# Macaron block: half-step channel-mix FFN, causal rotary attention, half-step FFN

A Trainium2 kernel in raw Bass, and a series of changes to it. Each change is traced through the code, then its result is given.

The kernel normalizes the rows of `X`, applies a gated channel-mix FFN with a half-weight residual, runs causal rotary attention over eight iterations of four heads each, and applies the FFN again. Every engine has its own instruction stream, and counted semaphores order them. PE projects, scores, transposes the probabilities and multiplies by values. ACT takes exponentials and evacuates PSUM, DVE takes maxima, reciprocals and residual halves, Pool normalizes probabilities and finishes the rotation, and SP moves data. `schedule` lays out each iteration as units and blocks, so projections for the next iteration fill gaps in the current one and scores run one unit ahead of the blocks that use them.

## The inputs

The reference program's inputs, by name, type and shape:

~~~text
L0_attn_x: float32 [2, 1024, 128]
L0_attn_wq: float32 [1024, 128]
L0_attn_bq: float32 [1024]
L0_attn_wk: float32 [1024, 128]
L0_attn_bk: float32 [1024]
L0_attn_wv: float32 [1024, 128]
L0_attn_bv: float32 [1024]
L0_attn_wo: float32 [128, 1024]
L0_attn_bo: float32 [128]
L0_ffn_W_r: float32 [128, 128]
L0_ffn_W_k: float32 [128, 128]
L0_ffn_W_v: float32 [128, 128]
L0_ffn_mu_r: float32 [128]
L0_ffn_mu_k: float32 [128]
~~~

## The kernel

This version passes the check below.

~~~python
from contextlib import ExitStack
import numpy as np
import concourse.bass as bass
from concourse import mybir
ALU = mybir.AluOpType
ACT = mybir.ActivationFunctionType
F32 = mybir.dt.float32
F32R = mybir.dt.float32r
BF16 = mybir.dt.bfloat16
AX_X = mybir.AxisListType.X
P = 128
B, S, E = 2, 1024, 128
H, DK = 16, 64
TILES = B * S // P
CHUNK = 512
CHUNKS = B * S // CHUNK
PER_CHUNK = CHUNK // P
QUAD = 4
QUADS = H // QUAD
ITERS = B * QUADS
HALF = DK // 2
EPS = 1e-5
SCALE = 1.0 / 8.0
MASKED = -1e30
W_QK = 4 * P
W_V = QUAD * DK
W_ALL = W_QK + W_V
UNITS = 2 * QUAD
BLOCKS = [4, 8]
BLOCK0 = [sum(BLOCKS[v % 2] for v in range(u)) for u in range(UNITS + 1)]
ALL_BLOCKS = BLOCK0[UNITS]
TILE_LEN = [(t + 1) * P for t in range(8)]
P_OFF = [sum(TILE_LEN[4 * g + k] for k in range(4) if 4 * g + k < t) + (0 if g == 0 else sum(TILE_LEN[:4]))
         for t in range(8) for g in [t // 4]]
P_COLS = sum(TILE_LEN)
PROJ = 16
FILLS = PROJ + 2
PROJ_ORDER = [(0, 0), (0, 1), (0, 4), (0, 5), (0, 2), (0, 3), (0, 6), (0, 7),
              (1, 0), (1, 1), (1, 4), (1, 5), (1, 2), (1, 3), (1, 6), (1, 7)]
PROJ_AT = [(1, 1), (1, 4), (2, 0), (2, 1), (2, 2), (2, 3), (3, 1), (3, 4),
           (4, 0), (4, 1), (4, 2), (4, 3), (5, 0), (5, 2), (5, 4), (5, 6)]
OUT_AT = [(7, 4), (0, 1)]
SCORE_AT = [[0, 1, 2, 3], [0, 1, 2, 3]]
CONSUME, ROUND = 1, 3
def first_col(g, j):
    return max(0, j - 4 * g) * P
def at(i, ahead, per, rest):
    return i * per + (ahead * per + rest)
def schedule(units, last):
    steps = []
    for n, u in enumerate(units):
        ahead = 1 if n and u == 0 else 0
        nxt = (ahead + 1, 0) if u == UNITS - 1 else (ahead, u + 1)
        before = SCORE_AT[(u - 1) % 2]
        for j in range(BLOCKS[u % 2]):
            now = SCORE_AT[u % 2]
            ready = [(*nxt, k) for k in range(4) if now[k] == j - 1]
            if j == 0:
                ready = [(ahead, u, k) for k in range(4) if before[k] == BLOCKS[(u - 1) % 2] - 1]
            steps.append(dict(
                ahead=ahead, unit=u, j=j,
                score=(*nxt, now.index(j)) if j in now else None, ready=ready,
                fills=[] if last else [f for f, place in enumerate(PROJ_AT) if place == (u, j)],
                outs=[g for g in range(2) if OUT_AT[g] == (u, j) and (n or u)],
                consume=[], consume_out=[], round=[]))
            if last and u == UNITS - 1:
                steps[-1].update(score=None, ready=ready if j == 0 else [])
    for n, s in enumerate(steps):
        for f in s["fills"]:
            steps[n + CONSUME]["consume"].append(f)
            if PROJ_ORDER[f][1] in (1, 3):
                steps[n + ROUND]["round"].append(f)
        for g in s["outs"]:
            steps[n + CONSUME]["consume_out"].append(g)
    return steps
def pair_of(f):
    c, what = PROJ_ORDER[f]
    return 2 * c + what // 2
def macaron(nc, x_in, w_heads, b_heads, wo_t, bv_in, bo_in, rope_in, wr_t, wk_t, wv_t, mu_in, odd_in, out):
    ctx = ExitStack()
    with ctx:
        def sb(name, shape, dt=F32):
            return ctx.enter_context(nc.sbuf_tensor(name, shape, dt))
        def ps(name, shape):
            return ctx.enter_context(nc.psum_tensor(name, shape, F32))
        def sem(name):
            return ctx.enter_context(nc.semaphore(name))
        xn_dram = nc.dram_tensor("xn_scratch", (CHUNKS, P, CHUNK), F32).ap()
        X = sb("X", [P, TILES, E])
        ident = sb("ident", [P, P])
        ident_bf = sb("ident_bf", [P, P], BF16)
        mask_bf = sb("mask_bf", [P, P], BF16)
        ffn_w = sb("ffn_w", [P, 3, P])
        mu = sb("mu", [P, 2])
        odd = sb("odd", [P, CHUNKS])
        bn = sb("bn", [P, TILES, 6])
        mv = sb("mv", [P, TILES, 2])
        var_eps = sb("var_eps", [P, TILES])
        rstd = sb("rstd", [P, TILES])
        neg_half = sb("neg_half", [P, PER_CHUNK])
        eps = sb("eps", [P, PER_CHUNK])
        x_raw = sb("x_raw", [P, CHUNK])
        xs1 = sb("xs1", [P, CHUNK], F32R)
        xs2 = sb("xs2", [P, CHUNK], F32R)
        w_raw = sb("w_raw", [P, W_ALL])
        ws1 = sb("ws1", [P, W_ALL], F32R)
        ws2 = sb("ws2", [P, W_ALL], F32R)
        b_raw = sb("b_raw", [P, 4])
        b_sc = sb("b_sc", [P, 4])
        wo_s = sb("wo_s", [P, QUAD, E])
        rope = sb("rope", [P, 4, S])
        rt = sb("rt", [P, 4, CHUNK])
        parts = sb("parts", [P, 8, S], F32R)
        QS = sb("QS", [P, QUAD, 2, S], F32R)
        KS = sb("KS", [P, QUAD, S], F32R)
        V_next = sb("V_next", [P, QUAD, 8, P], F32R)
        V = sb("V", [P, QUAD, 8, P], F32R)
        probs = sb("probs", [P, P_COLS])
        p1 = sb("p1", [P, 2, CHUNK], F32R)
        p2 = sb("p2", [P, 2, CHUNK], F32R)
        OT = sb("OT", [P, QUAD, S])
        neg_max = sb("neg_max", [P, 8])
        row_sum = sb("row_sum", [P, 8])
        recip = sb("recip", [P, 8])
        XN = rt[:, :, :].rearrange("p a b -> p (a b)").rearrange("p (t e) -> p t e", e=E)
        PAD = CHUNK + 1
        flat_OT = OT[:, :, :].rearrange("p a b -> p (a b)")
        XT = flat_OT[:, 0:1 + CHUNKS * PAD]
        TMP = flat_OT[:, 2560:2560 + CHUNK]
        bias_row = flat_OT[:, 3200:3200 + E]
        wo_all = flat_OT[:, 2560:2560 + 8 * E]
        bv_col = flat_OT[:, 3600:3608]
        bv_wide = flat_OT[:, 3640:3640 + P]
        bo_row = flat_OT[0:1, 3800:3800 + E]
        one_row = flat_OT[0:1, 3930:3930 + P]
        XR = probs[:, 0:CHUNKS * CHUNK]
        XK = probs[:, CHUNKS * CHUNK:2 * CHUNKS * CHUNK]
        flat_rope = rope[:, :, :].rearrange("p a b -> p (a b)")
        KA = flat_rope[:, 0:CHUNKS * CHUNK]
        SG = flat_rope[:, CHUNKS * CHUNK:2 * CHUNKS * CHUNK]
        cbias = sb("cbias", [P, E])
        SC = ps("SC", [P, 2, S])
        TB = ps("TB", [P, 2, CHUNK])
        OM = ps("OM", [P, 2, CHUNK])
        SC4 = SC[:, :, :].rearrange("p a b -> p (a b)")
        OM2 = OM[:, :, :].rearrange("p a b -> p (a b)")
        TB2 = TB[:, :, :].rearrange("p a b -> p (a b)")
        s_x = [sem(f"s_x{c}") for c in range(CHUNKS)]; s_small = sem("s_small"); s_setup = sem("s_setup"); s_ident = sem("s_ident")
        s_bn = sem("s_bn"); s_mv = sem("s_mv"); s_eps = sem("s_eps"); s_rstd = sem("s_rstd")
        s_xn = sem("s_xn"); s_xnt = sem("s_xnt"); s_xt = sem("s_xt"); s_prev = sem("s_prev")
        s_diff = sem("s_diff"); s_mix = sem("s_mix"); s_k = sem("s_k"); s_r = sem("s_r")
        s_relu = sem("s_relu"); s_ka = sem("s_ka"); s_sg = sem("s_sg"); s_v = sem("s_v")
        s_half = sem("s_half"); s_ffn = sem("s_ffn")
        s_bias_in = sem("s_bias_in"); s_bvw = sem("s_bvw"); s_bias_ps = sem("s_bias_ps"); s_bias = sem("s_bias")
        s_biased = sem("s_biased")
        s_scratch = sem("s_scratch"); s_rope_in = sem("s_rope_in"); s_out = sem("s_out")
        s_w_raw = sem("s_w_raw"); s_x_raw = sem("s_x_raw"); s_wo = sem("s_wo")
        s_ws1 = sem("s_ws1"); s_ws2 = sem("s_ws2"); s_xs1 = sem("s_xs1"); s_xs2 = sem("s_xs2")
        s_fill = sem("s_fill"); s_misc = sem("s_misc")
        s_rope = sem("s_rope"); s_radd = sem("s_radd"); s_rnd = sem("s_rnd"); s_sub = sem("s_sub")
        s_v1 = sem("s_v1")
        s_stack = [sem(f"s_stack{h}") for h in range(QUAD)]
        s_vcopy = [sem(f"s_vcopy{h}") for h in range(QUAD)]
        s_scores = sem("s_scores"); s_max = sem("s_max"); s_probs = sem("s_probs")
        s_recip = sem("s_recip"); s_norm = sem("s_norm")
        s_pt = sem("s_pt"); s_p1 = sem("s_p1"); s_p2 = sem("s_p2"); s_av = sem("s_av"); s_ot = sem("s_ot")
        BODY = schedule([1, 2, 3, 4, 5, 6, 7, 0], False)
        HEAD = schedule([0], False)
        TAIL = schedule([1, 2, 3, 4, 5, 6, 7], True)
        def out_no(i, g, last):
            return at(i, 0, FILLS, PROJ + g + (0 if last else PROJ))
        def score_no(i, tile):
            ahead, u, k = tile
            return at(i, ahead, 4 * UNITS, 4 * u + k)
        def block_no(i, ahead, u, j):
            return at(i, ahead, ALL_BLOCKS, BLOCK0[u] + j)
        def probs_of(u, k):
            t = 4 * (u % 2) + k
            return slice(P_OFF[t], P_OFF[t] + TILE_LEN[t]), t
        block = ctx.enter_context(nc.Block())
        @block.sync
        def _(sp):
            x_view = x_in.rearrange("b (t p) e -> p (b t) e", p=P)
            for c in range(CHUNKS):
                sp.dma_start(X[:, 4 * c:4 * c + 4, :], x_view[:, 4 * c:4 * c + 4, :]).then_inc(s_x[c], 16)
            sp.dma_start(ffn_w[:, 0, :], wr_t).then_inc(s_small, 16)
            sp.dma_start(ffn_w[:, 1, :], wk_t).then_inc(s_small, 16)
            sp.dma_start(ffn_w[:, 2, :], wv_t).then_inc(s_small, 16)
            sp.dma_start(mu[:, :], mu_in).then_inc(s_small, 16)
            sp.dma_start(odd[:, :], odd_in).then_inc(s_small, 16)
            sp.dma_start(wo_all.rearrange("p (c e) -> p c e", e=E),
                         wo_t.rearrange("(c p) e -> p c e", p=P)).then_inc(s_bias_in, 16)
            sp.dma_start(bv_col, bv_in).then_inc(s_bias_in, 16)
            sp.dma_start(bo_row, bo_in).then_inc(s_bias_in, 16)
            def load_weights(i):
                sp.dma_start(w_raw[:, :], w_heads[bass.ds(i % QUADS, 1)].rearrange("a p n -> (a p) n")
                             ).then_inc(s_w_raw, 16)
                sp.dma_start(b_raw[:, :], b_heads[bass.ds(i % QUADS, 1)].rearrange("a p n -> (a p) n")
                             ).then_inc(s_w_raw, 16)
            def load_x(i, c):
                sp.dma_start(x_raw[:, :], xn_dram[bass.ds(2 * ((i % ITERS) // QUADS) + c, 1)]
                             .rearrange("a p n -> (a p) n")).then_inc(s_x_raw, 16)
            def load_wo(i):
                for r in range(2):
                    sp.dma_start(wo_s[r * DK:(r + 1) * DK, :, :],
                                 wo_t.rearrange("(q h d) e -> q d h e", q=QUADS, h=QUAD)
                                 [bass.ds(i % QUADS, 1)].rearrange("a d h e -> (a d) h e")).then_inc(s_wo, 16)
            def stack(h):
                rows = slice(HALF * h, HALF * (h + 1))
                for strip, part in enumerate((0, 1, 0, 1)):
                    for half in range(2):
                        sp.dma_start(QS[HALF * strip:HALF * (strip + 1), h, half, :].bitcast(F32),
                                     parts[rows, part + 2 * half, :].bitcast(F32)).then_inc(s_stack[h], 16)
                for strip in range(4):
                    sp.dma_start(KS[HALF * strip:HALF * (strip + 1), h, :].bitcast(F32),
                                 parts[rows, 4 + strip, :].bitcast(F32)).then_inc(s_stack[h], 16)
            load_weights(0)
            for c in range(CHUNKS):
                sp.wait_ge(s_xt, CHUNKS + c + 1)
                sp.dma_start(xn_dram[c], XT[:, 1 + PAD * c + 1:1 + PAD * (c + 1)]).then_inc(s_scratch, 16)
            sp.wait_ge(s_ffn, CHUNKS)
            sp.dma_start(rope[:, :, :], rope_in).then_inc(s_rope_in, 16)
            sp.wait_ge(s_scratch, 16 * CHUNKS)
            load_x(0, 0)
            sp.wait_ge(s_xs2, 1)
            load_x(0, 1)
            sp.wait_ge(s_sub, 8)
            for h in range(QUAD):
                stack(h)
            sp.wait_ge(s_misc, PROJ)
            for h in range(QUAD):
                sp.dma_start(V[:, h, :, :].bitcast(F32), V_next[:, h, :, :].bitcast(F32)).then_inc(s_vcopy[h], 16)
            sp.wait_ge(s_ws2, 4)
            load_weights(1)
            sp.wait_ge(s_xs2, 2)
            load_x(1, 0)
            with sp.Fori(0, ITERS - 1) as i:
                sp.wait_ge(s_fill, i * FILLS + PROJ)
                sp.nop(nofuse=True)
                load_wo(i)
                sp.wait_ge(s_xs2, i * 2 + 3)
                sp.nop(nofuse=True)
                load_x(i + 1, 1)
                for h in range(QUAD):
                    if h == 0:
                        sp.wait_ge(s_sub, i * 8 + 16)
                        sp.nop(nofuse=True)
                        sp.wait_ge(s_misc, i * FILLS + 2 * PROJ)
                        sp.nop(nofuse=True)
                    sp.wait_ge(s_scores, i * 32 + 8 * h + 8)
                    sp.nop(nofuse=True)
                    stack(h)
                    sp.wait_ge(s_av, i * ALL_BLOCKS + BLOCK0[2 * h + 2])
                    sp.nop(nofuse=True)
                    sp.dma_start(V[:, h, :, :].bitcast(F32), V_next[:, h, :, :].bitcast(F32)).then_inc(s_vcopy[h], 16)
                sp.wait_ge(s_ws2, i * 4 + 8)
                sp.nop(nofuse=True)
                load_weights(i + 2)
                sp.wait_ge(s_xs2, i * 2 + 4)
                sp.nop(nofuse=True)
                load_x(i + 2, 0)
            sp.wait_ge(s_fill, (ITERS - 1) * FILLS + PROJ)
            load_wo(ITERS - 1)
            out_view = out.rearrange("b (t p) e -> p (b t) e", p=P)
            for c in range(CHUNKS):
                sp.wait_ge(s_ffn, CHUNKS + c + 1)
                sp.dma_start(out_view[:, 4 * c:4 * c + 4, :], X[:, 4 * c:4 * c + 4, :]).then_inc(s_out, 16)
            sp.wait_ge(s_out, 16 * CHUNKS)
        @block.gpsimd
        def _(pool):
            pool.memset(ident[:, :], 0.0).then_inc(s_setup, 1)
            pool.memset(mask_bf[:, :], 0.0).then_inc(s_setup, 1)
            pool.memset(neg_half[:, :], -0.5).then_inc(s_setup, 1)
            pool.memset(eps[:, :], EPS).then_inc(s_setup, 1)
            pool.memset(XT[:, 0:1], 0.0).then_inc(s_setup, 1)
            pool.memset(one_row, 1.0).then_inc(s_setup, 1)
            pool.wait_ge(s_setup, 6)
            pool.affine_select(out=ident[:, :], in_=ident[:, :], compare_op=ALU.not_equal, fill=1.0, base=0,
                               pattern=[[-1, P]], channel_multiplier=1).then_inc(s_setup, 1)
            pool.affine_select(out=mask_bf[:, :], in_=mask_bf[:, :], compare_op=ALU.is_ge, fill=MASKED, base=0,
                               pattern=[[-1, P]], channel_multiplier=1).then_inc(s_setup, 1)
            pool.wait_ge(s_setup, 8)
            pool.tensor_copy(ident_bf[:, :], ident[:, :]).then_inc(s_ident, 1)
            def norm_scale(n):
                with pool.Fori(0, CHUNKS) as c:
                    pool.wait_ge(s_mv, c * 4 + 16 * n + 4)
                    pool.nop(nofuse=True)
                    pool.tensor_tensor(var_eps[:, bass.ds(c * 4, 4)], mv[:, bass.ds(c * 4, 4), 1], eps[:, :],
                                       ALU.add).then_inc(s_eps, 1)
                    pool.wait_ge(s_eps, c + 4 * n + 1)
                    pool.nop(nofuse=True)
                    pool.tensor_tensor(rstd[:, bass.ds(c * 4, 4)], var_eps[:, bass.ds(c * 4, 4)],
                                       neg_half[:, :], ALU.pow).then_inc(s_rstd, 1)
            def token_shift(n, f):
                pool.wait_ge(s_small, 16 * 5)
                with pool.Fori(0, CHUNKS) as c:
                    pool.wait_ge(s_xt, c + 4 * n + 1)
                    pool.nop(nofuse=True)
                    pool.tensor_tensor(XT[:, bass.ds(c * PAD + 1, 1)], XT[:, bass.ds(c * PAD, 1)],
                                       odd[:, bass.ds(c, 1)], ALU.mult).then_inc(s_prev, 1)
                    pool.wait_ge(s_prev, c + 4 * f + 1)
                    pool.nop(nofuse=True)
                    pool.tensor_tensor(XR[:, bass.ds(c * CHUNK, CHUNK)], XT[:, bass.ds(c * PAD + 2, CHUNK)],
                                       XT[:, bass.ds(c * PAD + 1, CHUNK)], ALU.subtract).then_inc(s_diff, 1)
            norm_scale(0)
            token_shift(0, 0)
            norm_scale(1)
            pool.wait_ge(s_bias, 1)
            with pool.Fori(0, TILES) as t:
                pool.wait_ge(s_xn, t + TILES + 1)
                pool.nop(nofuse=True)
                pool.tensor_tensor(X[:, bass.ds(t, 1), :].rearrange("p a e -> p (a e)"),
                                   X[:, bass.ds(t, 1), :].rearrange("p a e -> p (a e)"),
                                   cbias[:, :], ALU.add).then_inc(s_biased, 1)
            def rotate_add(i, ahead, f, number):
                pool.wait_ge(s_rope, at(i, ahead, 8, 2 * pair_of(f) + 2))
                pool.wait_ge(s_misc, number + 1)
                pool.tensor_tensor(rt[:, 0, :], rt[:, 0, :], rt[:, 3, :], ALU.add).then_inc(s_radd, 1)
                pool.tensor_tensor(rt[:, 2, :], rt[:, 2, :], rt[:, 1, :], ALU.add).then_inc(s_radd, 1)
            def rotate_rest(i, ahead, f):
                c, what = PROJ_ORDER[f]
                base, cols = 4 * (what // 2), slice(c * CHUNK, (c + 1) * CHUNK)
                pool.wait_ge(s_rnd, at(i, ahead, 8, 2 * pair_of(f) + 2))
                for half in range(2):
                    pool.tensor_tensor(parts[:, base + 2 + half, cols], rt[:, 2 * half, :],
                                       parts[:, base + half, cols].bitcast(F32), ALU.subtract).then_inc(s_sub, 1)
            def normalize(i, tile):
                cols, slot = probs_of(*tile[1:])
                pool.wait_ge(s_recip, score_no(i, tile) + 1)
                pool.nop(nofuse=True)
                pool.tensor_scalar(probs[:, cols], probs[:, cols], recip[:, slot:slot + 1], 1.0,
                                   ALU.mult, ALU.mult).then_inc(s_norm, 1)
            def pool_run(i, steps):
                for s in steps:
                    for tile in s["ready"]:
                        normalize(i, tile)
                    for f in s["consume"]:
                        if PROJ_ORDER[f][1] in (1, 3):
                            rotate_add(i, 1, f, at(i, 0, FILLS, PROJ + f))
                    for f in s["round"]:
                        rotate_rest(i, 1, f)
            for f in range(PROJ):
                if PROJ_ORDER[f][1] in (1, 3):
                    rotate_add(0, 0, f, f)
                    rotate_rest(0, 0, f)
            for k in range(4):
                normalize(0, (0, 0, k))
            pool_run(0, HEAD)
            with pool.Fori(0, ITERS - 1) as i:
                pool_run(i, BODY)
            pool_run(ITERS - 1, TAIL)
            norm_scale(2)
            token_shift(2, 1)
        @block.scalar
        def _(act):
            def transposed(n):
                with act.Fori(0, CHUNKS) as c:
                    act.wait_ge(s_xnt, c + 4 * n + 1)
                    act.nop(nofuse=True)
                    act.activation(XT[:, bass.ds(c * PAD + 2, CHUNK)], SC4[:, bass.ds(c * CHUNK, CHUNK)],
                                   ACT.Copy).then_inc(s_xt, 1)
            def gates(f):
                with act.Fori(0, CHUNKS) as c:
                    act.wait_ge(s_k, c + 4 * f + 1)
                    act.nop(nofuse=True)
                    act.activation(KA[:, bass.ds(c * CHUNK, CHUNK)], TB2[:, bass.ds((c % 2) * CHUNK, CHUNK)],
                                   ACT.Relu).then_inc(s_relu, 1)
                    act.wait_ge(s_relu, c + 4 * f + 1)
                    act.nop(nofuse=True)
                    act.activation(KA[:, bass.ds(c * CHUNK, CHUNK)], KA[:, bass.ds(c * CHUNK, CHUNK)],
                                   ACT.Square).then_inc(s_ka, 1)
                    act.wait_ge(s_r, c + 4 * f + 1)
                    act.nop(nofuse=True)
                    act.activation(SG[:, bass.ds(c * CHUNK, CHUNK)], SC4[:, bass.ds(c * CHUNK, CHUNK)],
                                   ACT.Sigmoid).then_inc(s_sg, 1)
            transposed(0)
            gates(0)
            transposed(1)
            def split_weights(i, ahead):
                act.wait_ge(s_w_raw, at(i, ahead, 32, 32))
                act.activation(ws1[:, 0:2 * P], w_raw[:, 0:2 * P], ACT.Copy, scale=SCALE).then_inc(s_ws1, 1)
                act.activation(ws1[:, 2 * P:], w_raw[:, 2 * P:], ACT.Copy).then_inc(s_ws1, 1)
            def split_x(i, ahead, c):
                act.wait_ge(s_x_raw, at(i, ahead, 32, 16 * c + 16))
                act.activation(xs1[:, :], x_raw[:, :], ACT.Copy).then_inc(s_xs1, 1)
            def value_head(i, ahead, f, number):
                c, what = PROJ_ORDER[f]
                act.wait_ge(s_fill, number + 1)
                act.activation(V_next[:, :, 4 * c + what - 4, 0:DK],
                               OM[:, 1, 0:W_V].rearrange("p (h d) -> p h d", h=QUAD), ACT.Copy).then_inc(s_v1, 1)
            def rotate_round(i, ahead, f):
                c, what = PROJ_ORDER[f]
                for half in range(2):
                    act.wait_ge(s_radd, at(i, ahead, 8, 2 * pair_of(f) + half + 1))
                    act.activation(parts[:, 4 * (what // 2) + half, c * CHUNK:(c + 1) * CHUNK], rt[:, 2 * half, :],
                                   ACT.Copy).then_inc(s_rnd, 1)
            def exponentials(i, tile):
                cols, slot = probs_of(*tile[1:])
                n = score_no(i, tile)
                act.wait_ge(s_max, n + 1)
                act.activation(probs[:, cols], SC[:, tile[2] % 2, 0:TILE_LEN[slot]], ACT.Exp,
                               bias=neg_max[:, slot:slot + 1], accum_out=row_sum[:, slot:slot + 1]
                               ).then_inc(s_probs, 1)
            def act_run(i, steps, first=False, last=False):
                for s in steps:
                    ahead, u, j = s["ahead"], s["unit"], s["j"]
                    m = block_no(i, ahead, u, j)
                    slot, cols = (BLOCK0[u] + j) % 2, slice(first_col(u % 2, j), CHUNK)
                    act.wait_ge(s_pt, m + 1)
                    if not first or j >= 2:
                        act.wait_ge(s_av, m - 1)
                    act.activation(p1[:, slot, cols], TB[:, slot, cols], ACT.Copy).then_inc(s_p1, 1)
                    if s["score"]:
                        if s["score"][2] == 0 and not first:
                            act.wait_ge(s_pt, block_no(i, ahead, u, 0))
                        exponentials(i, s["score"])
                    if j == 0 and not first:
                        evacuate(i, ahead, u)
                    for f in s["consume"]:
                        if PROJ_ORDER[f][1] >= 4:
                            value_head(i, 1, f, at(i, 0, FILLS, PROJ + f))
                        if f == 7:
                            act.wait_ge(s_fill, at(i, 0, FILLS, PROJ + 8))
                            split_x(i, 1, 1)
                    for f in s["round"]:
                        if f == 1:
                            for h in range(QUAD):
                                act.wait_ge(s_stack[h], at(i, 0, 192, 192))
                        rotate_round(i, 1, f)
                    if (u, j) == (1, 0) and not last:
                        act.wait_ge(s_fill, at(i, 0, FILLS, PROJ))
                        split_weights(i, 1)
                        split_x(i, 1, 0)
                        for h in range(QUAD):
                            act.wait_ge(s_vcopy[h], at(i, 0, 16, 16))
            def evacuate(i, ahead, u):
                h, g = ((u - 1) % UNITS) // 2, (u - 1) % 2
                act.wait_ge(s_av, block_no(i, ahead, u, 0))
                act.activation(OT[:, h, g * CHUNK:(g + 1) * CHUNK], OM[:, 0, :], ACT.Copy).then_inc(s_ot, 1)
            split_weights(0, 0)
            split_x(0, 0, 0)
            for f in range(PROJ):
                if PROJ_ORDER[f][1] >= 4:
                    value_head(0, 0, f, f)
                if PROJ_ORDER[f][1] in (1, 3):
                    rotate_round(0, 0, f)
                if f == 7:
                    act.wait_ge(s_fill, 8)
                    split_x(0, 0, 1)
            for k in range(4):
                exponentials(0, (0, 0, k))
            act_run(0, HEAD, first=True)
            with act.Fori(0, ITERS - 1) as i:
                act_run(i, BODY)
            act_run(ITERS - 1, TAIL, last=True)
            evacuate(ITERS - 1, 1, 0)
            transposed(2)
            gates(1)
        @block.vector
        def _(dve):
            def norm_input(n, ready):
                for t in range(TILES):
                    if t % PER_CHUNK == 0:
                        ready(t // PER_CHUNK)
                    dve.bn_stats(bn[:, t, :], X[:, t, :]).then_inc(s_bn, 1)
                    if t:
                        dve.wait_ge(s_bn, TILES * n + t)
                        dve.bn_aggr(mv[:, t - 1, :], bn[:, t - 1, :]).then_inc(s_mv, 1)
                dve.wait_ge(s_bn, TILES * n + TILES)
                dve.bn_aggr(mv[:, TILES - 1, :], bn[:, TILES - 1, :]).then_inc(s_mv, 1)
                with dve.Fori(0, CHUNKS) as c:
                    dve.wait_ge(s_rstd, c + 4 * n + 1)
                    for t in range(PER_CHUNK):
                        tile = bass.ds(c * 4 + t, 1)
                        dve.tensor_scalar(XN[:, tile, :].rearrange("p a e -> p (a e)"),
                                          X[:, tile, :].rearrange("p a e -> p (a e)"),
                                          mv[:, tile, 0], rstd[:, tile],
                                          ALU.subtract, ALU.mult).then_inc(s_xn, 1)
            def mix(f):
                with dve.Fori(0, CHUNKS) as c:
                    dve.wait_ge(s_diff, c + 4 * f + 1)
                    here = bass.ds(c * CHUNK, CHUNK)
                    prev = XT[:, bass.ds(c * PAD + 1, CHUNK)]
                    dve.scalar_tensor_tensor(out=XK[:, here], in0=XR[:, here], scalar=mu[:, 1:2], in1=prev,
                                             op0=ALU.mult, op1=ALU.add).then_inc(s_mix, 1)
                    dve.scalar_tensor_tensor(out=XR[:, here], in0=XR[:, here], scalar=mu[:, 0:1], in1=prev,
                                             op0=ALU.mult, op1=ALU.add).then_inc(s_mix, 1)
            def combine(f):
                for c in range(CHUNKS):
                    dve.wait_ge(s_v, 4 * f + c + 1)
                    dve.wait_ge(s_sg, 4 * f + c + 1)
                    if c:
                        dve.wait_ge(s_ffn, 4 * f + c)
                    dve.scalar_tensor_tensor(out=TMP, in0=OM[:, c % 2, :], scalar=0.5,
                                             in1=SG[:, c * CHUNK:(c + 1) * CHUNK], op0=ALU.mult,
                                             op1=ALU.mult).then_inc(s_half, 1)
                    dve.wait_ge(s_half, 4 * f + c + 1)
                    x = X[:, c * 4:c * 4 + 4, :].rearrange("p t e -> p (t e)")
                    dve.tensor_tensor(x, x, TMP, ALU.add).then_inc(s_ffn, 1)
            norm_input(0, lambda c: dve.wait_ge(s_x[c], 16))
            dve.wait_ge(s_bias_ps, 1)
            dve.tensor_copy(cbias[:, :], OM[:, 1, 0:E]).then_inc(s_bias, 1)
            mix(0)
            combine(0)
            norm_input(1, lambda c: dve.wait_ge(s_ffn, c + 1))
            def split_weights(i, ahead):
                dve.wait_ge(s_ws1, at(i, ahead, 2, 2))
                dve.scalar_tensor_tensor(out=ws2[:, 0:2 * P], in0=w_raw[:, 0:2 * P], scalar=SCALE,
                                         in1=ws1[:, 0:2 * P].bitcast(F32), op0=ALU.mult,
                                         op1=ALU.subtract).then_inc(s_ws2, 1)
                dve.tensor_tensor(ws2[:, 2 * P:], w_raw[:, 2 * P:], ws1[:, 2 * P:].bitcast(F32),
                                  ALU.subtract).then_inc(s_ws2, 1)
                dve.tensor_scalar(b_sc[:, 0:2], b_raw[:, 0:2], SCALE, None, ALU.mult).then_inc(s_ws2, 1)
                dve.tensor_copy(b_sc[:, 2:4], b_raw[:, 2:4]).then_inc(s_ws2, 1)
                dve.wait_ge(s_ws2, at(i, ahead, 4, 4))
            def split_x(i, ahead, c):
                dve.wait_ge(s_xs1, at(i, ahead, 2, c + 1))
                dve.tensor_tensor(xs2[:, :], x_raw[:, :], xs1[:, :].bitcast(F32), ALU.subtract).then_inc(s_xs2, 1)
            def rotate(i, ahead, f, number):
                c, what = PROJ_ORDER[f]
                cols = slice(c * CHUNK, (c + 1) * CHUNK)
                dve.wait_ge(s_fill, number + 1)
                if what % 2 == 0 and not (isinstance(i, int) and ahead == 0 and pair_of(f) == 0):
                    dve.wait_ge(s_sub, at(i, ahead, 8, 2 * pair_of(f)))
                for table in (0, 1):
                    product = dve.scalar_tensor_tensor(
                        out=rt[:, 2 * (what % 2) + table, :], in0=OM[:, 1, :], scalar=b_sc[:, what:what + 1],
                        in1=rope[:, [[0, 1], [2, 3]][what % 2][table], cols], op0=ALU.add, op1=ALU.mult)
                    product.then_inc(s_rope if table == 0 else s_misc, 1)
            def value_rest(i, ahead, f, number):
                c, what = PROJ_ORDER[f]
                dve.wait_ge(s_v1, at(i, ahead, 8, 4 * c + what - 4 + 1))
                dve.tensor_tensor(V_next[:, :, 4 * c + what - 4, DK:P],
                                  OM[:, 1, 0:W_V].rearrange("p (h d) -> p h d", h=QUAD),
                                  V_next[:, :, 4 * c + what - 4, 0:DK].bitcast(F32),
                                  ALU.subtract).then_inc(s_misc, 1)
            def maximum(i, tile):
                slot = probs_of(*tile[1:])[1]
                dve.wait_ge(s_scores, score_no(i, tile) + 1)
                dve.tensor_reduce(neg_max[:, slot:slot + 1], SC[:, tile[2] % 2, 0:TILE_LEN[slot]], AX_X, ALU.max,
                                  negate=True).then_inc(s_max, 1)
            def reciprocal(i, tile):
                slot = probs_of(*tile[1:])[1]
                dve.wait_ge(s_probs, score_no(i, tile) + 1)
                dve.reciprocal(recip[:, slot:slot + 1], row_sum[:, slot:slot + 1]).then_inc(s_recip, 1)
            def add_output(i, g, number):
                x = X[:, bass.ds((i // QUADS) * 8 + 4 * g, 4), :].rearrange("p t e -> p (t e)")
                dve.wait_ge(s_fill, number + 1)
                dve.tensor_tensor(x, OM[:, 1, :], x, ALU.add).then_inc(s_misc, 1)
            def dve_run(i, steps, first=False, last=False):
                for s in steps:
                    ahead, u, j = s["ahead"], s["unit"], s["j"]
                    m = block_no(i, ahead, u, j)
                    cols, slot = slice(first_col(u % 2, j), CHUNK), (BLOCK0[u] + j) % 2
                    if j == 0:
                        for tile in s["ready"]:
                            reciprocal(i, tile)
                    dve.wait_ge(s_p1, m + 1)
                    if not first or j >= 2:
                        dve.wait_ge(s_av, m - 1)
                    dve.tensor_tensor(p2[:, slot, cols], TB[:, slot, cols],
                                      p1[:, slot, cols].bitcast(F32),
                                      ALU.subtract).then_inc(s_p2, 1)
                    for tile in s["ready"] if j else []:
                        reciprocal(i, tile)
                    if s["score"]:
                        maximum(i, s["score"])
                    for f in s["consume"]:
                        number = at(i, 0, FILLS, PROJ + f)
                        (rotate if PROJ_ORDER[f][1] < 4 else value_rest)(i, 1, f, number)
                        if f == 7:
                            split_x(i, 1, 1)
                    for g in s["consume_out"]:
                        add_output(i, g, out_no(i, g, last))
                    if (u, j) == (1, 0) and not last:
                        split_weights(i, 1)
                        split_x(i, 1, 0)
            dve.wait_ge(s_rope_in, 16)
            split_weights(0, 0)
            split_x(0, 0, 0)
            for f in range(PROJ):
                (rotate if PROJ_ORDER[f][1] < 4 else value_rest)(0, 0, f, f)
                if f == 7:
                    split_x(0, 0, 1)
            for k in range(4):
                maximum(0, (0, 0, k))
                reciprocal(0, (0, 0, k))
            dve_run(0, HEAD, first=True)
            dve.wait_ge(s_biased, TILES)
            with dve.Fori(0, ITERS - 1) as i:
                dve_run(i, BODY)
            dve_run(ITERS - 1, TAIL, last=True)
            add_output(ITERS - 1, 1, out_no(ITERS - 1, 1, True))
            norm_input(2, lambda c: dve.wait_ge(s_misc, PROJ + FILLS * (ITERS - 1) + 2))
            mix(1)
            combine(1)
        @block.tensor
        def _(pe):
            def transpose_input(n):
                for t in range(TILES):
                    pe.wait_ge(s_xn, TILES * n + t + 1)
                    done = pe.transpose(SC4[:, t * P:(t + 1) * P], XN[:, t, :], ident[:, :])
                    if t % PER_CHUNK == PER_CHUNK - 1:
                        done.then_inc(s_xnt, 1)
            def ffn(f):
                def keys_gates(c):
                    here = slice(c * CHUNK, (c + 1) * CHUNK)
                    pe.wait_ge(s_mix, 8 * f + 2 * c + 2)
                    if c >= 2:
                        pe.wait_ge(s_relu, 4 * f + c - 1)
                    pe.matmul(TB[:, c % 2, :], ffn_w[:, 1, :], XK[:, here], start=True, stop=True).then_inc(s_k, 1)
                    for t in range(PER_CHUNK):
                        tile = slice(c * CHUNK + t * P, c * CHUNK + (t + 1) * P)
                        done = pe.matmul(SC4[:, tile], XR[:, tile], ffn_w[:, 0, :], start=True, stop=True)
                    done.then_inc(s_r, 1)
                def values(c):
                    pe.wait_ge(s_ka, 4 * f + c + 1)
                    if c >= 2:
                        pe.wait_ge(s_half, 4 * f + c - 1)
                    for t in range(PER_CHUNK):
                        done = pe.matmul(OM[:, c % 2, t * P:(t + 1) * P],
                                         KA[:, c * CHUNK + t * P:c * CHUNK + (t + 1) * P], ffn_w[:, 2, :],
                                         start=True, stop=True)
                    done.then_inc(s_v, 1)
                keys_gates(0)
                for c in range(1, CHUNKS):
                    keys_gates(c)
                    values(c - 1)
                values(CHUNKS - 1)
            pe.wait_ge(s_ident, 1)
            pe.wait_ge(s_bias_in, 16 * 3)
            for c in range(8):
                pe.matmul(OM[:, 1, 0:E], bv_col[:, c:c + 1].to_broadcast([P, P]), wo_all[:, c * E:(c + 1) * E],
                          start=(c == 0), stop=False)
            pe.matmul(OM[:, 1, 0:E], one_row, bo_row, start=False, stop=True).then_inc(s_bias_ps, 1)
            transpose_input(0)
            pe.wait_ge(s_small, 16 * 5)
            pe.wait_ge(s_bias, 1)
            ffn(0)
            transpose_input(1)
            def project(i, ahead, f, number):
                c, what = PROJ_ORDER[f]
                if not (isinstance(number, int) and number == 0):
                    pe.wait_ge(s_misc, number)
                pe.wait_ge(s_ws2, at(i, ahead, 4, 4))
                pe.wait_ge(s_xs2, at(i, ahead, 2, c + 1))
                for n, (w, x) in enumerate(((ws1, xs1), (ws1, xs2), (ws2, xs1))):
                    if what < 4:
                        done = pe.matmul(OM[:, 1, :], w[:, what * P:(what + 1) * P], x[:, :],
                                         start=(n == 0), stop=(n == 2))
                    else:
                        done = pe.matmul(OM[:, 1, 0:W_V], x[:, (what - 4) * P:(what - 3) * P], w[:, W_QK:],
                                         start=(n == 0), stop=(n == 2))
                done.then_inc(s_fill, 1)
            def scores(i, tile):
                ahead, u, k = tile
                h, t = u // 2, 4 * (u % 2) + k
                n = score_no(i, tile)
                if k == 0:
                    pe.wait_ge(s_stack[h], at(i, ahead, 192, 192))
                if not (isinstance(n, int) and n < 2):
                    pe.wait_ge(s_probs, n - 1)
                for half in range(2):
                    for c0 in range(0, TILE_LEN[t], CHUNK):
                        c1 = min(c0 + CHUNK, TILE_LEN[t])
                        pe.matmul(SC[:, k % 2, c0:c1], QS[:, h, half, t * P:(t + 1) * P], KS[:, h, c0:c1],
                                  start=(half == 0), stop=(half == 1 and c1 < TILE_LEN[t]))
                pe.matmul(SC[:, k % 2, t * P:(t + 1) * P], ident_bf[:, :], mask_bf[:, :],
                          start=False, stop=True).then_inc(s_scores, 1)
            def transposes(i, ahead, u, j, first):
                m = block_no(i, ahead, u, j)
                if j == 0:
                    pe.wait_ge(s_norm, at(i, ahead, 4 * UNITS, 4 * u + 4))
                if not first or j >= 2:
                    pe.wait_ge(s_p2, m - 1)
                for k in range(first_col(u % 2, j) // P, 4):
                    off = probs_of(u, k)[0].start + j * P
                    done = pe.transpose(TB[:, (BLOCK0[u] + j) % 2, k * P:(k + 1) * P], probs[:, off:off + P],
                                        ident[:, :])
                done.then_inc(s_pt, 1)
            def values(i, ahead, u, j, first=False):
                h, g, m = u // 2, u % 2, block_no(i, ahead, u, j)
                cols = slice(first_col(g, j), CHUNK)
                pe.wait_ge(s_p2, m + 1)
                if j == 0:
                    pe.wait_ge(s_vcopy[h], at(i, ahead, 16, 16))
                    if not first:
                        pe.wait_ge(s_ot, at(i, ahead, UNITS, u))
                pe.matmul(OM[:, 0, cols], V[:, h, j, :], p1[:, (BLOCK0[u] + j) % 2, cols],
                          start=(j == 0), stop=False)
                pe.matmul(OM[:, 0, cols], V[:, h, j, :], p2[:, (BLOCK0[u] + j) % 2, cols],
                          start=False, stop=(j == BLOCKS[g] - 1)).then_inc(s_av, 1)
            def project_out(i, g, number):
                pe.wait_ge(s_misc, number)
                pe.wait_ge(s_wo, at(i, 0, 32, 32))
                pe.wait_ge(s_ot, at(i, 0, UNITS, UNITS - 1 + g))
                for t in range(4):
                    for h in range(QUAD):
                        done = pe.matmul(OM[:, 1, t * P:(t + 1) * P],
                                         OT[:, h, (4 * g + t) * P:(4 * g + t + 1) * P], wo_s[:, h, :],
                                         start=(h == 0), stop=(h == QUAD - 1))
                done.then_inc(s_fill, 1)
            def pe_run(i, steps, first=False, last=False):
                for s in steps:
                    ahead, u, j = s["ahead"], s["unit"], s["j"]
                    transposes(i, ahead, u, j, first)
                    if s["score"]:
                        scores(i, s["score"])
                    if j:
                        values(i, ahead, u, j - 1, first)
                    elif not first:
                        v = (u - 1) % UNITS
                        values(i, ahead - (u == 0), v, BLOCKS[v % 2] - 1)
                    for f in s["fills"]:
                        project(i, 1, f, at(i, 0, FILLS, PROJ + f))
                    for g in s["outs"]:
                        project_out(i, g, out_no(i, g, last))
            for f in range(PROJ):
                project(0, 0, f, f)
            for k in range(4):
                scores(0, (0, 0, k))
            pe_run(0, HEAD, first=True)
            with pe.Fori(0, ITERS - 1) as i:
                pe_run(i, BODY)
            pe_run(ITERS - 1, TAIL, last=True)
            values(ITERS - 1, 0, UNITS - 1, BLOCKS[1] - 1)
            project_out(ITERS - 1, 1, out_no(ITERS - 1, 1, True))
            transpose_input(2)
            ffn(1)
def rotary_tables():
    theta = np.float32(10000.0) ** (np.arange(0, DK, 2, dtype=np.float32) / np.float32(DK))
    freqs = np.arange(S, dtype=np.float32)[:, None] * (np.float32(1.0) / theta)[None, :]
    emb = np.concatenate([freqs, freqs], axis=-1).T
    even, odd = np.tile(emb[0::2], (QUAD, 1)), np.tile(emb[1::2], (QUAD, 1))
    return np.stack([np.cos(even), np.sin(odd), np.cos(odd), -np.sin(even)], axis=1).astype(np.float32)
def kernel(**inputs):
    import concourse.bacc as bacc
    from concourse.bass_utils import run_bass_kernel_spmd
    a = {k: np.asarray(v) for k, v in inputs.items()}
    def halves(w):
        w = w.reshape(QUADS, QUAD, HALF, 2, -1).transpose(0, 3, 1, 2, 4)
        return w.reshape(QUADS, 2, P, -1)
    qk = np.concatenate([halves(a["L0_attn_wq"]), halves(a["L0_attn_wk"])], axis=1)
    qk = qk.transpose(0, 3, 1, 2).reshape(QUADS, E, W_QK)
    wv = a["L0_attn_wv"].reshape(QUADS, W_V, E).transpose(0, 2, 1)
    biases = np.concatenate([halves(a["L0_attn_bq"]), halves(a["L0_attn_bk"])], axis=1)[..., 0]
    odd = np.zeros((P, CHUNKS), np.float32)
    odd[:, 1::2] = 1.0
    arrays = {
        "x": a["L0_attn_x"],
        "w_heads": np.concatenate([qk, wv], axis=2),
        "b_heads": biases.transpose(0, 2, 1),
        "wo_t": a["L0_attn_wo"].T,
        "bv": a["L0_attn_bv"].reshape(8, P).T,
        "bo": a["L0_attn_bo"].reshape(1, E),
        "rope": rotary_tables(),
        "wr_t": a["L0_ffn_W_r"].T,
        "wk_t": a["L0_ffn_W_k"].T,
        "wv_t": a["L0_ffn_W_v"].T,
        "mu": np.stack([a["L0_ffn_mu_r"], a["L0_ffn_mu_k"]], axis=1),
        "odd": odd,
    }
    arrays = {k: np.ascontiguousarray(v) for k, v in arrays.items()}
    nc = bacc.Bacc("TRN2", target_bir_lowering=False, num_devices=1)
    aps = [nc.dram_tensor("in_" + k, v.shape, F32, kind="ExternalInput").ap() for k, v in arrays.items()]
    out = nc.dram_tensor("y", (B, S, E), F32, kind="ExternalOutput").ap()
    macaron(nc, *aps, out)
    result = run_bass_kernel_spmd(nc, [{"in_" + k: v for k, v in arrays.items()}], core_ids=[0])
    return result.results[0]["y"]
~~~

## The check

Each version is built for the chip and then run in the instruction-level simulator with its race detector on. The run must end, and the outputs must be finite and agree with the reference within bounds. A version can fail by a data race (a PSUM bank conflict among them), a semaphore race, a deadlock, NaN or inf, wrong values, a read of memory that it has not written, or a refusal by the build. The simulator fills memory that was never written with NaN and refuses most reads of bytes that still belong to an earlier tile.

## Change 1, to the kernel above

~~~diff
--- before.py
+++ after.py
@@ -486,16 +486,15 @@
                     dve.scalar_tensor_tensor(out=XR[:, here], in0=XR[:, here], scalar=mu[:, 0:1], in1=prev,
                                              op0=ALU.mult, op1=ALU.add).then_inc(s_mix, 1)
             def combine(f):
-                for c in range(CHUNKS):
-                    dve.wait_ge(s_v, 4 * f + c + 1)
-                    dve.wait_ge(s_sg, 4 * f + c + 1)
-                    if c:
-                        dve.wait_ge(s_ffn, 4 * f + c)
-                    dve.scalar_tensor_tensor(out=TMP, in0=OM[:, c % 2, :], scalar=0.5,
-                                             in1=SG[:, c * CHUNK:(c + 1) * CHUNK], op0=ALU.mult,
+                with dve.Fori(0, CHUNKS) as c:
+                    dve.wait_ge(s_v, c + 4 * f + 1)
+                    dve.wait_ge(s_sg, c + 4 * f + 1)
+                    dve.wait_ge(s_ffn, c + 4 * f)
+                    dve.scalar_tensor_tensor(out=TMP, in0=OM2[:, bass.ds((c % 2) * CHUNK, CHUNK)], scalar=0.5,
+                                             in1=SG[:, bass.ds(c * CHUNK, CHUNK)], op0=ALU.mult,
                                              op1=ALU.mult).then_inc(s_half, 1)
-                    dve.wait_ge(s_half, 4 * f + c + 1)
-                    x = X[:, c * 4:c * 4 + 4, :].rearrange("p t e -> p (t e)")
+                    dve.wait_ge(s_half, c + 4 * f + 1)
+                    x = X[:, bass.ds(c * 4, 4), :].rearrange("p t e -> p (t e)")
                     dve.tensor_tensor(x, x, TMP, ALU.add).then_inc(s_ffn, 1)
             norm_input(0, lambda c: dve.wait_ge(s_x[c], 16))
             dve.wait_ge(s_bias_ps, 1)
@@ -552,16 +551,13 @@
                     ahead, u, j = s["ahead"], s["unit"], s["j"]
                     m = block_no(i, ahead, u, j)
                     cols, slot = slice(first_col(u % 2, j), CHUNK), (BLOCK0[u] + j) % 2
-                    if j == 0:
-                        for tile in s["ready"]:
-                            reciprocal(i, tile)
                     dve.wait_ge(s_p1, m + 1)
                     if not first or j >= 2:
                         dve.wait_ge(s_av, m - 1)
                     dve.tensor_tensor(p2[:, slot, cols], TB[:, slot, cols],
                                       p1[:, slot, cols].bitcast(F32),
                                       ALU.subtract).then_inc(s_p2, 1)
-                    for tile in s["ready"] if j else []:
+                    for tile in s["ready"]:
                         reciprocal(i, tile)
                     if s["score"]:
                         maximum(i, s["score"])
~~~

The change rolls `combine` into a `dve.Fori` loop with register-indexed slices, and in `dve_run` issues every ready `reciprocal` after the `p2` subtraction, at `j == 0` too. Two things are to be checked: whether the `s_recip` counts behind the `s_norm` wait in `transposes` can arrive before `dve_run` waits on `s_p1`, and whether the rolled `s_ffn` wait orders each reuse of `TMP`.

For unit 1 at `j == 0`, `schedule` lists one tile in `ready`, (0, 1, 3), whose `score_no` is 4 + 3 = 7. The prologue issues four reciprocals and `HEAD` issues three, at `j` = 1, 2 and 3. So `s_recip` and `s_norm` both stand at 7 when `BODY` begins. The eighth `reciprocal` now lies behind `dve.wait_ge(s_p1, m + 1)` with m = 4, which asks for 5 where `HEAD` has supplied 4.

The fifth `s_p1` is ACT's, behind its wait for `s_pt` at 5. The fifth `s_pt` is PE's, and `transposes` first waits for `s_norm` at 4 * 1 + 4 = 8. The eighth `s_norm` is Pool's, and `normalize` waits for `s_recip` at 8. That count comes from the `reciprocal` DVE cannot reach.

In `combine`, each add that reads `TMP` raises `s_ffn` once, and trip c waits for c + 4 * f, so add c - 1 has finished before `TMP` is rewritten. The second call starts at 4, which the first supplied. `TMP` is ordered; the circle stops the first trip of the main loop.

Verdict: it deadlocks.

Result: the version deadlocked.

~~~text
DeadlockException: Deadlock detected!
simulate(): machine quiescent with 5 timeline(s) still parked — deadlock:
  Core 0: DVE waits for ACT, ACT waits for PE, PE waits for PL, PL waits for DVE.
  The program has branches, so an instruction said to be still to come may never run.
  Core 0: DVE is stuck at I-2297 (RegisterAlu, just before kernel.py:557): s_p1 (Sem161) is 4 and must be >= 5. ACT I-1063 (Activation, kernel.py:412) would add 1, but comes 1 instruction after I-1061, where ACT is stuck; 91 more instructions would add to it.
  Core 0: ACT is stuck at I-1061 (RegisterAlu, just before kernel.py:412): s_pt (Sem160) is 4 and must be >= 5. PE I-3619 (Matmult, kernel.py:674) would add 1, but comes 4 instructions after I-5206, where PE is stuck; 91 more instructions would add to it.
[cut]
~~~

## Change 2, to the kernel above

~~~diff
--- before.py
+++ after.py
@@ -284,22 +284,18 @@
             def norm_scale(n):
                 with pool.Fori(0, CHUNKS) as c:
                     pool.wait_ge(s_mv, c * 4 + 16 * n + 4)
-                    pool.nop(nofuse=True)
-                    pool.tensor_tensor(var_eps[:, bass.ds(c * 4, 4)], mv[:, bass.ds(c * 4, 4), 1], eps[:, :],
-                                       ALU.add).then_inc(s_eps, 1)
+                    pool.tensor_scalar(var_eps[:, bass.ds(c * 4, 4)], mv[:, bass.ds(c * 4, 4), 1], EPS, 1.0,
+                                       ALU.add, ALU.mult).then_inc(s_eps, 1)
                     pool.wait_ge(s_eps, c + 4 * n + 1)
-                    pool.nop(nofuse=True)
                     pool.tensor_tensor(rstd[:, bass.ds(c * 4, 4)], var_eps[:, bass.ds(c * 4, 4)],
                                        neg_half[:, :], ALU.pow).then_inc(s_rstd, 1)
             def token_shift(n, f):
                 pool.wait_ge(s_small, 16 * 5)
                 with pool.Fori(0, CHUNKS) as c:
                     pool.wait_ge(s_xt, c + 4 * n + 1)
-                    pool.nop(nofuse=True)
                     pool.tensor_tensor(XT[:, bass.ds(c * PAD + 1, 1)], XT[:, bass.ds(c * PAD, 1)],
                                        odd[:, bass.ds(c, 1)], ALU.mult).then_inc(s_prev, 1)
                     pool.wait_ge(s_prev, c + 4 * f + 1)
-                    pool.nop(nofuse=True)
                     pool.tensor_tensor(XR[:, bass.ds(c * CHUNK, CHUNK)], XT[:, bass.ds(c * PAD + 2, CHUNK)],
                                        XT[:, bass.ds(c * PAD + 1, CHUNK)], ALU.subtract).then_inc(s_diff, 1)
             norm_scale(0)
@@ -308,7 +304,6 @@
             pool.wait_ge(s_bias, 1)
             with pool.Fori(0, TILES) as t:
                 pool.wait_ge(s_xn, t + TILES + 1)
-                pool.nop(nofuse=True)
                 pool.tensor_tensor(X[:, bass.ds(t, 1), :].rearrange("p a e -> p (a e)"),
                                    X[:, bass.ds(t, 1), :].rearrange("p a e -> p (a e)"),
                                    cbias[:, :], ALU.add).then_inc(s_biased, 1)
@@ -486,16 +481,15 @@
                     dve.scalar_tensor_tensor(out=XR[:, here], in0=XR[:, here], scalar=mu[:, 0:1], in1=prev,
                                              op0=ALU.mult, op1=ALU.add).then_inc(s_mix, 1)
             def combine(f):
-                for c in range(CHUNKS):
-                    dve.wait_ge(s_v, 4 * f + c + 1)
-                    dve.wait_ge(s_sg, 4 * f + c + 1)
-                    if c:
-                        dve.wait_ge(s_ffn, 4 * f + c)
-                    dve.scalar_tensor_tensor(out=TMP, in0=OM[:, c % 2, :], scalar=0.5,
-                                             in1=SG[:, c * CHUNK:(c + 1) * CHUNK], op0=ALU.mult,
+                with dve.Fori(0, CHUNKS) as c:
+                    dve.wait_ge(s_v, c + 4 * f + 1)
+                    dve.wait_ge(s_sg, c + 4 * f + 1)
+                    dve.wait_ge(s_ffn, c + 4 * f)
+                    dve.scalar_tensor_tensor(out=TMP, in0=OM2[:, bass.ds((c % 2) * CHUNK, CHUNK)], scalar=0.5,
+                                             in1=SG[:, bass.ds(c * CHUNK, CHUNK)], op0=ALU.mult,
                                              op1=ALU.mult).then_inc(s_half, 1)
-                    dve.wait_ge(s_half, 4 * f + c + 1)
-                    x = X[:, c * 4:c * 4 + 4, :].rearrange("p t e -> p (t e)")
+                    dve.wait_ge(s_half, c + 4 * f + 1)
+                    x = X[:, bass.ds(c * 4, 4), :].rearrange("p t e -> p (t e)")
                     dve.tensor_tensor(x, x, TMP, ALU.add).then_inc(s_ffn, 1)
             norm_input(0, lambda c: dve.wait_ge(s_x[c], 16))
             dve.wait_ge(s_bias_ps, 1)
~~~

The change drops the `pool.nop` after waits in the pool's setup loops, adds `EPS` as an immediate through `tensor_scalar`, and rolls `combine` into a `dve.Fori` loop. Two things are to be checked: whether each register-valued pool wait still holds the instruction directly behind it, and whether the rolled `combine` addresses the same `OM`, `SG` and `X` slices under the same semaphore counts.

Pool still issues `pool.wait_ge(s_mv, c * 4 + 16 * n + 4)` directly ahead of the `tensor_scalar`; the dropped nop carried no count and no data. The Trainium skill, "PSUM — Partial Sum Buffer", states that GpSimd's queue is strict FIFO, so nothing behind a blocked wait starts. Between the write and the read of `var_eps` stands the `s_eps` wait for c + 4 * n + 1, and between the two `XT` steps the `s_prev` wait for c + 4 * f + 1. Both counts are raised on completion of the producer. In the bias loop, `t + TILES + 1` is reached after the second norm has read tile t. The immediates give (variance + 1e-5) * 1.0, the sum the `eps` tile gave.

`OM2` is `OM` flattened, so offset `(c % 2) * CHUNK` is bank c % 2. The `SG` and `X` slices keep starts 512c and 4c. The `s_v`, `s_sg` and `s_half` waits keep c + 4f + 1. `s_ffn` waits for c + 4f: 0 for the first trip of the first call, 4 for the second call, already supplied. Both places hold.

Verdict: it passes the check.

Result: the version passed the check.

## Change 3, on top of change 2

~~~diff
--- before.py
+++ after.py
@@ -145,7 +145,7 @@
         SC4 = SC[:, :, :].rearrange("p a b -> p (a b)")
         OM2 = OM[:, :, :].rearrange("p a b -> p (a b)")
         TB2 = TB[:, :, :].rearrange("p a b -> p (a b)")
-        s_x = [sem(f"s_x{c}") for c in range(CHUNKS)]; s_small = sem("s_small"); s_setup = sem("s_setup"); s_ident = sem("s_ident")
+        s_x = sem("s_x"); s_small = sem("s_small"); s_setup = sem("s_setup"); s_ident = sem("s_ident")
         s_bn = sem("s_bn"); s_mv = sem("s_mv"); s_eps = sem("s_eps"); s_rstd = sem("s_rstd")
         s_xn = sem("s_xn"); s_xnt = sem("s_xnt"); s_xt = sem("s_xt"); s_prev = sem("s_prev")
         s_diff = sem("s_diff"); s_mix = sem("s_mix"); s_k = sem("s_k"); s_r = sem("s_r")
@@ -182,7 +182,7 @@
         def _(sp):
             x_view = x_in.rearrange("b (t p) e -> p (b t) e", p=P)
             for c in range(CHUNKS):
-                sp.dma_start(X[:, 4 * c:4 * c + 4, :], x_view[:, 4 * c:4 * c + 4, :]).then_inc(s_x[c], 16)
+                sp.dma_start(X[:, 4 * c:4 * c + 4, :], x_view[:, 4 * c:4 * c + 4, :]).then_inc(s_x, 16)
             sp.dma_start(ffn_w[:, 0, :], wr_t).then_inc(s_small, 16)
             sp.dma_start(ffn_w[:, 1, :], wk_t).then_inc(s_small, 16)
             sp.dma_start(ffn_w[:, 2, :], wv_t).then_inc(s_small, 16)
@@ -284,18 +284,22 @@
             def norm_scale(n):
                 with pool.Fori(0, CHUNKS) as c:
                     pool.wait_ge(s_mv, c * 4 + 16 * n + 4)
-                    pool.tensor_scalar(var_eps[:, bass.ds(c * 4, 4)], mv[:, bass.ds(c * 4, 4), 1], EPS, 1.0,
-                                       ALU.add, ALU.mult).then_inc(s_eps, 1)
+                    pool.nop(nofuse=True)
+                    pool.tensor_tensor(var_eps[:, bass.ds(c * 4, 4)], mv[:, bass.ds(c * 4, 4), 1], eps[:, :],
+                                       ALU.add).then_inc(s_eps, 1)
                     pool.wait_ge(s_eps, c + 4 * n + 1)
+                    pool.nop(nofuse=True)
                     pool.tensor_tensor(rstd[:, bass.ds(c * 4, 4)], var_eps[:, bass.ds(c * 4, 4)],
                                        neg_half[:, :], ALU.pow).then_inc(s_rstd, 1)
             def token_shift(n, f):
                 pool.wait_ge(s_small, 16 * 5)
                 with pool.Fori(0, CHUNKS) as c:
                     pool.wait_ge(s_xt, c + 4 * n + 1)
+                    pool.nop(nofuse=True)
                     pool.tensor_tensor(XT[:, bass.ds(c * PAD + 1, 1)], XT[:, bass.ds(c * PAD, 1)],
                                        odd[:, bass.ds(c, 1)], ALU.mult).then_inc(s_prev, 1)
                     pool.wait_ge(s_prev, c + 4 * f + 1)
+                    pool.nop(nofuse=True)
                     pool.tensor_tensor(XR[:, bass.ds(c * CHUNK, CHUNK)], XT[:, bass.ds(c * PAD + 2, CHUNK)],
                                        XT[:, bass.ds(c * PAD + 1, CHUNK)], ALU.subtract).then_inc(s_diff, 1)
             norm_scale(0)
@@ -304,6 +308,7 @@
             pool.wait_ge(s_bias, 1)
             with pool.Fori(0, TILES) as t:
                 pool.wait_ge(s_xn, t + TILES + 1)
+                pool.nop(nofuse=True)
                 pool.tensor_tensor(X[:, bass.ds(t, 1), :].rearrange("p a e -> p (a e)"),
                                    X[:, bass.ds(t, 1), :].rearrange("p a e -> p (a e)"),
                                    cbias[:, :], ALU.add).then_inc(s_biased, 1)
@@ -453,16 +458,16 @@
             gates(1)
         @block.vector
         def _(dve):
-            def norm_input(n, ready):
+            def norm_input(n, ready, per, start):
+                with dve.Fori(0, CHUNKS) as c:
+                    dve.wait_ge(ready, c * per + start)
+                    for t in range(PER_CHUNK):
+                        tile = bass.ds(c * 4 + t, 1)
+                        dve.bn_stats(bn[:, tile, :].rearrange("p a s -> p (a s)"),
+                                     X[:, tile, :].rearrange("p a e -> p (a e)")).then_inc(s_bn, 1)
                 for t in range(TILES):
-                    if t % PER_CHUNK == 0:
-                        ready(t // PER_CHUNK)
-                    dve.bn_stats(bn[:, t, :], X[:, t, :]).then_inc(s_bn, 1)
-                    if t:
-                        dve.wait_ge(s_bn, TILES * n + t)
-                        dve.bn_aggr(mv[:, t - 1, :], bn[:, t - 1, :]).then_inc(s_mv, 1)
-                dve.wait_ge(s_bn, TILES * n + TILES)
-                dve.bn_aggr(mv[:, TILES - 1, :], bn[:, TILES - 1, :]).then_inc(s_mv, 1)
+                    dve.wait_ge(s_bn, TILES * n + t + 1)
+                    dve.bn_aggr(mv[:, t, :], bn[:, t, :]).then_inc(s_mv, 1)
                 with dve.Fori(0, CHUNKS) as c:
                     dve.wait_ge(s_rstd, c + 4 * n + 1)
                     for t in range(PER_CHUNK):
@@ -491,12 +496,12 @@
                     dve.wait_ge(s_half, c + 4 * f + 1)
                     x = X[:, bass.ds(c * 4, 4), :].rearrange("p t e -> p (t e)")
                     dve.tensor_tensor(x, x, TMP, ALU.add).then_inc(s_ffn, 1)
-            norm_input(0, lambda c: dve.wait_ge(s_x[c], 16))
+            norm_input(0, s_x, 16, 16)
             dve.wait_ge(s_bias_ps, 1)
             dve.tensor_copy(cbias[:, :], OM[:, 1, 0:E]).then_inc(s_bias, 1)
             mix(0)
             combine(0)
-            norm_input(1, lambda c: dve.wait_ge(s_ffn, c + 1))
+            norm_input(1, s_ffn, 1, 1)
             def split_weights(i, ahead):
                 dve.wait_ge(s_ws1, at(i, ahead, 2, 2))
                 dve.scalar_tensor_tensor(out=ws2[:, 0:2 * P], in0=w_raw[:, 0:2 * P], scalar=SCALE,
@@ -546,16 +551,13 @@
                     ahead, u, j = s["ahead"], s["unit"], s["j"]
                     m = block_no(i, ahead, u, j)
                     cols, slot = slice(first_col(u % 2, j), CHUNK), (BLOCK0[u] + j) % 2
-                    if j == 0:
-                        for tile in s["ready"]:
-                            reciprocal(i, tile)
                     dve.wait_ge(s_p1, m + 1)
                     if not first or j >= 2:
                         dve.wait_ge(s_av, m - 1)
                     dve.tensor_tensor(p2[:, slot, cols], TB[:, slot, cols],
                                       p1[:, slot, cols].bitcast(F32),
                                       ALU.subtract).then_inc(s_p2, 1)
-                    for tile in s["ready"] if j else []:
+                    for tile in s["ready"]:
                         reciprocal(i, tile)
                     if s["score"]:
                         maximum(i, s["score"])
@@ -585,7 +587,8 @@
                 dve_run(i, BODY)
             dve_run(ITERS - 1, TAIL, last=True)
             add_output(ITERS - 1, 1, out_no(ITERS - 1, 1, True))
-            norm_input(2, lambda c: dve.wait_ge(s_misc, PROJ + FILLS * (ITERS - 1) + 2))
+            dve.wait_ge(s_misc, PROJ + FILLS * (ITERS - 1) + 2)
+            norm_input(2, s_misc, 0, PROJ + FILLS * (ITERS - 1) + 2)
             mix(1)
             combine(1)
         @block.tensor
~~~

The change merges the `s_x` semaphores into one, rolls the `bn_stats` loop, restores the pool's nops and `eps` tensor, and issues all ready reciprocals after the `p2` subtraction. Two things are to be checked: whether each `s_x` threshold implies that the matching chunk of `X` has landed, and whether `s_recip` can reach the count behind `s_norm` before `dve_run` waits on `s_p1`.

SP issues four loads of `X` back to back, each with `.then_inc(s_x, 16)`, and no wait stands between them. Each covers 128 partitions and so runs on 16 DMA engines that finish independently, each posting +1; see the Trainium skill, "DMA: Bandwidth & Descriptors". DVE's first trip waits for `c * per + start` = 16 and then reads tiles 0 to 3. Four engine completions from each of the four loads already add up to 16, while twelve engines of the first load are still writing. The threshold does not name chunk 0, so `bn_stats` may read elements of `X` that have not landed. Thresholds 32 and 48 are open in the same manner.

In `dve_run` the reciprocal of tile (0, 1, 3) now follows `dve.wait_ge(s_p1, m + 1)`, a wait for 5. ACT raises that count behind `s_pt` at 5, PE raises `s_pt` behind `s_norm` at 8, and Pool raises `s_norm` behind `s_recip` at 8, which is this reciprocal. That is a second fault, a deadlock. `norm_input(0, s_x, 16, 16)` is the first work on DVE's stream, so the ambiguous `s_x` wait is met first.

Verdict: it fails with a semaphore race.

Result: the version failed with a semaphore race.

~~~text
SemaphoreRace: DVE (I-5308) waits for semaphore $100 s_x >= 16, which can be met by SP (I-52) (incremented it to 16) and also by SP (I-55) (incremented it to 64): on hardware the wait may pass after either.
~~~

## Change 4, to the kernel above

~~~diff
--- before.py
+++ after.py
@@ -284,22 +284,18 @@
             def norm_scale(n):
                 with pool.Fori(0, CHUNKS) as c:
                     pool.wait_ge(s_mv, c * 4 + 16 * n + 4)
-                    pool.nop(nofuse=True)
-                    pool.tensor_tensor(var_eps[:, bass.ds(c * 4, 4)], mv[:, bass.ds(c * 4, 4), 1], eps[:, :],
-                                       ALU.add).then_inc(s_eps, 1)
+                    pool.tensor_scalar(var_eps[:, bass.ds(c * 4, 4)], mv[:, bass.ds(c * 4, 4), 1], EPS, 1.0,
+                                       ALU.add, ALU.mult).then_inc(s_eps, 1)
                     pool.wait_ge(s_eps, c + 4 * n + 1)
-                    pool.nop(nofuse=True)
                     pool.tensor_tensor(rstd[:, bass.ds(c * 4, 4)], var_eps[:, bass.ds(c * 4, 4)],
                                        neg_half[:, :], ALU.pow).then_inc(s_rstd, 1)
             def token_shift(n, f):
                 pool.wait_ge(s_small, 16 * 5)
                 with pool.Fori(0, CHUNKS) as c:
                     pool.wait_ge(s_xt, c + 4 * n + 1)
-                    pool.nop(nofuse=True)
                     pool.tensor_tensor(XT[:, bass.ds(c * PAD + 1, 1)], XT[:, bass.ds(c * PAD, 1)],
                                        odd[:, bass.ds(c, 1)], ALU.mult).then_inc(s_prev, 1)
                     pool.wait_ge(s_prev, c + 4 * f + 1)
-                    pool.nop(nofuse=True)
                     pool.tensor_tensor(XR[:, bass.ds(c * CHUNK, CHUNK)], XT[:, bass.ds(c * PAD + 2, CHUNK)],
                                        XT[:, bass.ds(c * PAD + 1, CHUNK)], ALU.subtract).then_inc(s_diff, 1)
             norm_scale(0)
@@ -308,7 +304,6 @@
             pool.wait_ge(s_bias, 1)
             with pool.Fori(0, TILES) as t:
                 pool.wait_ge(s_xn, t + TILES + 1)
-                pool.nop(nofuse=True)
                 pool.tensor_tensor(X[:, bass.ds(t, 1), :].rearrange("p a e -> p (a e)"),
                                    X[:, bass.ds(t, 1), :].rearrange("p a e -> p (a e)"),
                                    cbias[:, :], ALU.add).then_inc(s_biased, 1)
~~~

The change removes the `pool.nop` after each register-valued wait in `norm_scale`, `token_shift` and the bias loop, and adds `EPS` as an immediate through `tensor_scalar`. Two things are to be checked: whether each register-valued `pool.wait_ge` by itself holds the instruction that follows it, and whether `tensor_scalar` with `EPS` and 1.0 leaves in `var_eps` the values that the `ALU.pow` step needs.

Each of these `pool.wait_ge` calls stands on Pool's stream directly ahead of the instruction it guards, and the dropped nop raised no semaphore. Pool's queue is strict FIFO, so a blocked wait also blocks what follows. In `norm_scale`, 4c + 16n + 4 counts of `s_mv` mean that `bn_aggr` has written the four `mv` tiles of chunk c. The `s_eps` wait separates the write of `var_eps` from the `ALU.pow` read. In `token_shift`, `s_xt` at c + 4n + 1 covers chunk c and the last column of chunk c - 1, and `s_prev` covers the single-column product before the subtraction. In the bias loop, `s_xn` at t + 17 means the second norm has read tile t of `X`.

`tensor_scalar` applies `ALU.add` with `EPS` and then `ALU.mult` with 1.0, so each element is variance + 1e-5 in fp32, unchanged by the product. `bass.ds(c * 4, 4)` selects the same four columns of `mv` and `var_eps`. Columns are rewritten for the next n only after DVE has passed `s_rstd` for the previous one. `ALU.pow` with -0.5 receives the same operand.

Verdict: it passes the check.

Result: the version passed the check.

## Change 5, to the kernel above

~~~diff
--- before.py
+++ after.py
@@ -236,10 +236,8 @@
             load_x(1, 0)
             with sp.Fori(0, ITERS - 1) as i:
                 sp.wait_ge(s_fill, i * FILLS + PROJ)
-                sp.nop(nofuse=True)
                 load_wo(i)
                 sp.wait_ge(s_xs2, i * 2 + 3)
-                sp.nop(nofuse=True)
                 load_x(i + 1, 1)
                 for h in range(QUAD):
                     if h == 0:
~~~

The change removes two `sp.nop` instructions from the sync engine's main loop, those between the `s_fill` wait and `load_wo(i)` and between the `s_xs2` wait and `load_x(i + 1, 1)`. Two things are to be checked: whether the `s_fill` wait still keeps `load_wo` from overwriting `wo_s` before its readers finish, and whether the `s_xs2` wait still keeps `load_x` off `x_raw` while it is read.

The readers of `wo_s` are the matmuls of `project_out`. The prologue raises `s_fill` 16 times, and each iteration raises it 18 times: 16 projections, then `project_out` for g = 0 and g = 1. The wait for i * 18 + 16 is therefore met by the last matmul of g = 1 of iteration i - 1. Matmuls complete in program order, so every earlier read of `wo_s` is finished. At i = 0 no reader exists. Both DMAs of `load_wo` come behind that wait, and PE reads the new weights after `s_wo` reaches 32i + 32.

ACT reads `x_raw` into `xs1`, and DVE, after waiting for `s_xs1`, reads it again and raises `s_xs2`. Two raises come from the prologue and two from each iteration, so 2i + 3 means that both engines have read the first half for iteration i + 1. `load_x(i + 1, 1)` then overwrites it.

The nops carried no count. The Trainium skill, "DMA: Bandwidth & Descriptors", places a semaphore wait on the issuing sequencer before dispatch, so each wait alone holds the DMA behind it.

Verdict: it passes the check.

Result: the version passed the check.
